# A change to a kernel

A Trainium2 kernel in raw Bass for eight cores. Each change is traced through the code before it is run; then its result is given, and at the end why.

## The inputs

From the reference program:

~~~python
kernel_name = 'mk_seq_preln_d1_jaxref_1024_4da2b6'
~~~

The reference program's inputs, by name, type and shape, before any split over the cores:

~~~text
L0_attn_hidden_states: float32 [8, 2048, 1024]
L0_attn_Wq: float32 [1024, 1024]
L0_attn_bq: float32 [1024]
L0_attn_Wk: float32 [1024, 1024]
L0_attn_bk: float32 [1024]
L0_attn_Wv: float32 [1024, 1024]
L0_attn_bv: float32 [1024]
L0_attn_Wo: float32 [1024, 1024]
L0_attn_bo: float32 [1024]
L0_ffn_wqkv: float32 [2, 1024, 1536]
L0_ffn_q_scale: float32 [2, 64]
L0_ffn_k_scale: float32 [2, 64]
L0_ffn_wo: float32 [2, 512, 1024]
L0_ffn_ln_g: float32 [2, 1024]
L0_ffn_ln_b: float32 [2, 1024]
L0_ffn_w1: float32 [2, 1024, 5460]
L0_ffn_b1: float32 [2, 5460]
L0_ffn_w2: float32 [2, 2730, 1024]
L0_ffn_b2: float32 [2, 1024]
~~~

## The kernel

This version passes the check below. Parts that the changes do not touch are left out, as marked.

~~~python
import contextlib
import numpy as np
import ml_dtypes
import concourse.bass as bass
import concourse.mybir as mybir
from concourse.bass_utils import run_bass_kernel_spmd
F32 = mybir.dt.float32
BF16 = mybir.dt.bfloat16
AF = mybir.ActivationFunctionType
ALU = mybir.AluOpType
AX = mybir.AxisListType
BF = ml_dtypes.bfloat16
N = 2048
DM = 1024
NT = 16
# ... lines 16 to 19 left out
def _outer_rope_tables():
# ... lines 21 to 25 left out
    cos = np.zeros((N, 64), np.float64)
    sin = np.zeros((N, 64), np.float64)
    for c, pos in enumerate((f_ids, h_ids, w_ids)):
# ... lines 29 to 31 left out
        cos[:, c * 20:(c + 1) * 20] = np.concatenate([np.cos(freq), np.cos(freq)], -1)
        sin[:, c * 20:(c + 1) * 20] = np.concatenate([np.sin(freq), np.sin(freq)], -1)
    cos[:, 60:] = 1.0
    sin[:, 60:] = 0.0
# ... lines 36 to 41 left out
    return cos, sin, R
def _inner_xpos_tables():
# ... lines 44 to 52 left out
    return (np.cos(freqs) * scale, np.sin(freqs) * scale,
            np.cos(freqs) / scale, np.sin(freqs) / scale)
# ... lines 55 to 65 left out
def host_constants():
    c = {}
    both = lambda a: np.ascontiguousarray(np.concatenate([a.T, a.T], 0))
    cosO, sinO, R_O = _outer_rope_tables()
    c["cosO"] = both(cosO).astype(BF)
    c["sinO"] = both(sinO).astype(BF)
# ... lines 72 to 81 left out
def host_weights(w):
# ... lines 83 to 94 left out
    o["bv_rep"] = np.ascontiguousarray(np.broadcast_to(first_heads_first(w["L0_attn_bv"]), (128, 1024)))
# ... lines 96 to 131 left out
class Sem:
    def __init__(self, handle, table, known):
        self.handle, self.table, self.known, self.count = handle, table, known, 0
    def up(self, *key, by=1):
        self.count += by
        self.table[key] = self.count
        return self.handle, by
    def at(self, *key):
        return self.handle, self.table[key] if self.known else 1
# ... lines 141 to 151 left out
def build_program(values, known):
# ... lines 153 to 157 left out
    dconst = {nm: nc.dram_tensor("c_" + nm, list(a.shape),
# ... lines 159 to 161 left out
    wshapes = {
        "wq_t": (8, 128, 1024), "wk_t": (8, 128, 1024), "wv_r": (8, 128, 1024),
        "wo_r": (8, 128, 1024), "par": (128, 160), "bv_rep": (128, 1024), "bo_rep": (128, 1024),
# ... lines 165 to 170 left out
    dw = {nm: nc.dram_tensor(nm, list(sh), F32, kind="ExternalInput").ap()
# ... lines 172 to 181 left out
    with stack:
# ... lines 183 to 204 left out
        va = SB("va", [128, NT, 8, 3, 64], BF16, outer)
# ... lines 206 to 210 left out
        cosO = SB("cosO", [128, N], BF16, outer); sinO = SB("sinO", [128, N], BF16, outer)
# ... lines 212 to 218 left out
        b_rep = SB("b_rep", [128, 1024], F32, outer)
# ... lines 220 to 239 left out
        inner = contextlib.ExitStack()
        xfT = SB("xfT", [128, DC, 2052], F32, inner)
        xb = SB("xb", [128, DC, 2052], BF16, inner)
        tab = contextlib.ExitStack()
        cq8 = SB("cq8", [128, N], BF16, tab); sq8 = SB("sq8", [128, N], BF16, tab)
        ckb = SB("ckb", [128, N], BF16, tab); skb = SB("skb", [128, N], BF16, tab)
        tab.close()
        w1 = [SB(f"w1_{i}", [128, 1024], BF16, inner) for i in range(5)]
        x2 = [SB(f"x2_{i}", [128, 512], BF16, inner) for i in (6, 7)]
        xc = [SB(f"xc{i}", [128, 512], F32, inner) for i in range(2)]
        att = contextlib.ExitStack()
        CAi = SB("CAi", [128, 512], F32, att); CBi = SB("CBi", [128, 512], F32, att)
        rdi = SB("rdi", [128, 512], F32, att)
        qri = [SB(f"qri{i}", [128, 512], BF16, att) for i in range(2)]
        wvi_st = contextlib.ExitStack()
        wvi = SB("wvi", [128, DC, 512], BF16, wvi_st)
        wvi_st.close()
        Ei = [SB(f"Ei{i}", [128, 2, 512], BF16, att) for i in range(4)]
        att.close()
        fin = contextlib.ExitStack()
        xr = [SB(f"xr{i}", [128, 1024], F32, fin) for i in range(4)]
        fin.close()
        hn = SB("hn", [128, DC, 1024], BF16, inner)
        vst = contextlib.ExitStack()
        last = contextlib.ExitStack()
        El = [SB(f"El{i}", [128, 2, 512], BF16, last) for i in range(4)]
        CAl = SB("CAl", [128, 512], F32, last); CBl = SB("CBl", [128, 512], F32, last)
        rdl = SB("rdl", [128, 512], F32, last)
        xc += [SB(f"xc{i}", [128, 512], F32, last) for i in (2, 3)]
        last.close()
        vi = SB("vi", [128, 4, NT, 3, 64], BF16, vst)
        cxi = SB("cxi", [128, 4, N], BF16, vst)
        more = contextlib.ExitStack()
        w1 += [SB(f"w1_{i}", [128, 1024], BF16, more) for i in (5, 6)]
        more.close()
        qi1 = SB("qi1", [128, N], BF16, vst)
        wst = contextlib.ExitStack()
        qi0 = SB("qi0", [128, N], BF16, wst); ki0 = SB("ki0", [128, N], BF16, wst)
        wst.close()
        woi = SB("woi", [128, 4, 1024], BF16, vst)
        more = contextlib.ExitStack()
        w1 += [SB("w1_7", [128, 1024], BF16, more)]
        more.close()
        ki1 = SB("ki1", [128, N], BF16, vst)
        wqi = [SB(f"wqi{i}", [128, 1024], BF16, vst) for i in range(3)]
        qi = (qi0, qi1); ki = (ki0, ki1)
        vst.close()
        h2 = SB("h2", [128, NU, 1024], BF16, inner)
        w2 = [SB(f"w2_{i}", [128, 11 * 128], BF16, inner) for i in range(5)]
        gg = [SB(f"gg{i}", [128, 512], BF16, inner) for i in range(2)]
        SB("pad3", [128, 1152], BF16, inner)
        rot_st = contextlib.ExitStack()
        sqi = [SB(f"sqi{i}", [128, 512], BF16, rot_st) for i in range(2)]
        u1 = [SB(f"u1_{i}", [128, 512], F32, rot_st) for i in range(2)]
        u2 = [SB(f"u2_{i}", [128, 512], F32, rot_st) for i in range(2)]
        rn = [SB(f"rn{i}", [128, 512], F32, rot_st) for i in range(2)]
        rot_st.close()
        mu = [SB(f"mu{i}", [128, 512], F32, inner) for i in range(2)]
        rs = [SB(f"rs{i}", [128, 512], F32, inner) for i in range(2)]
        x2 = [SB(f"x2_{i}", [128, 512], BF16, inner) for i in range(6)] + x2
        inner.close()
        XS = [ctxT.bitcast(F32)[:, i, :] for i in range(8)]
        HT = lambda c, t0, w: hT[:, c, t0:t0 + w]
        XB = lambda c, t0, w: xb[:, c, t0 + (c < 4):t0 + (c < 4) + w]
        XF = lambda c, t0, w: xfT[:, c, t0 + (c < 4):t0 + (c < 4) + w]
        cst = sem("const_loaded"); idl = sem("idb_loaded"); ini = sem("memset_done"); vones = sem("va_ones")
        x_ld = ring("x_loaded", 8)
        bst = sem("row_stats"); rlv = sem("row_lnvar"); rrs = sem("row_rstd"); h_rdy = sem("h_ready")
        h_tp = sem("h_transposed"); hT_ev = sem("hT_evicted")
        wv_ld = ring("wv_loaded", 8); v_mm = sem("v_mm"); v_ev = sem("v_evicted")
        bvr = sem("bv_loaded")
        def sp_x_tile(e, t):
            if t >= 8:
                e.wait_ge(*h_rdy.at(t - 8))
            e.dma_start(XS[t % 8], x_d[t * 128:(t + 1) * 128, :]).then_inc(*x_ld[t % 8].up(t, by=16))
        def sp_ln1(e):
            sp_x_tile(e, 0)
            e.dma_start(mats, dconst["mats"]).then_inc(*idl.up("idb", by=16))
            for t in (1, 2, 3):
                sp_x_tile(e, t)
# ... lines 320 to 340 stand in the diff
                e.wait_ge(*h_rdy.at(t - 2) if ph == 0 else h0_rdy.at(t - 2))
            for i in range(2):
                e.bn_stats(bns[:, t % 2, i * 6:(i + 1) * 6],
                           src[:, i * 512:(i + 1) * 512]).then_inc(*bst.up(ph, t, i))
            e.wait_ge(*bst.at(ph, t, 1))
            e.bn_aggr(bnm[:, t % 2, :], bns[:, t % 2, :]).then_inc(*bst.up(ph, t))
            e.wait_ge(*bst.at(ph, t))
            e.tensor_scalar(nmean[:, t % 2:t % 2 + 1], bnm[:, t % 2, 0:1], -1.0, None, ALU.mult,
                            ALU.bypass).then_inc(*bst.up(ph, t, "neg"))
        def act_row_rstd(e, ph, t):
            e.wait_ge(*bst.at(ph, t))
            e.activation(lnv[:, t % 2:t % 2 + 1], bnm[:, t % 2, 1:2], AF.Ln,
                         bias=eps5).then_inc(*rlv.up(ph, t))
            e.wait_ge(*rlv.at(ph, t))
            i = t % 2
            e.activation(rstd[:, i:i + 1], lnv[:, i:i + 1], AF.Exp, scale=-0.5).then_inc(*rrs.up(ph, t))
            e.wait_ge(*bst.at(ph, t, "neg"))
            e.wait_ge(*rrs.at(ph, t))
            e.activation(nmr[:, i:i + 1], rstd[:, i:i + 1], AF.Identity,
                         scale=nmean[:, i:i + 1]).then_inc(*rrs.up(ph, t, "mean"))
            e.wait_ge(*rrs.at(ph, t, "mean"))
        def dve_ln1(e):
            e.memset(ones, 1.0).then_inc(*ini.up("ones"))
# ... lines 364 to 370 stand in the diff
                s, r = divmod(t - 6, 4)
                for j in (2 * s, 2 * s + 1):
                    if r == 0 and 0 <= s < 4:
                        dve_qk_raw(e, 0, j)
                    elif r == 1 and 0 <= s < 4:
# ... lines 376 to 387 stand in the diff
            pairs = lambda a: a.rearrange("p (a d) -> p a d", a=8)
            e.tensor_tensor(va[:, t, :, 2 * h, :], pairs(BANK[n % 4]), pairs(b_rep[:, h * 512:(h + 1) * 512]),
                            ALU.add).then_inc(*v_ev.up(n))
        def act_ln1(e):
            e.wait_ge(*ini.at("ln125"))
            e.activation(lnv[:, 0:1], eps5, AF.Ln).then_inc(*rlv.up("tables"))
            e.wait_ge(*rlv.at("tables"))
            for t in range(NT + 1):
                if t < NT:
                    i = t % 2
                    act_row_rstd(e, 0, t)
                    if t >= 2:
                        e.wait_ge(*h_tp.at(t - 2))
                    e.activation(h1[i], XS[t % 8], AF.Identity, bias=nmr[:, i:i + 1],
                                 scale=rstd[:, i:i + 1]).then_inc(*h_rdy.up(t))
                if t >= 1:
                    e.wait_ge(*h_tp.at(t - 1))
                    e.copy(hT[:, :, (t - 1) * 128:t * 128],
                           TP1[(t - 1) % 2].rearrange("p (c n) -> p c n", c=DC)).then_inc(*hT_ev.up(t - 1))
# ... lines 407 to 418 stand in the diff
                if s == 1:
                    for g in (1, 2, 3):
                        pool_wqk(e, g)
                for j in (2 * s, 2 * s + 1):
                    pool_qk_sum(e, 0, j)
                for t in range(4 * s, 4 * s + 4):
                    e.memset(va[:, t, :, 1, :], 1.0).then_inc(*vones.up(t))
            vones.up("ones", by=0)
            for c in range(DC):
                if c == 0:
                    e.wait_ge(*v_mm.at(2 * NT - 1))
                e.dma_start(wvo[:, c, :], dw["wo_r"][c]).then_inc(*wo_ld.up(c, by=16))
        def pe_v(e, n):
            t, h = V_ORDER[n]
            e.wait_ge(*hT_ev.at(t))
            if n >= 4:
                e.wait_ge(*v_ev.at(n - 4))
            for c in range(DC):
                if t == 0 and c % 2 == 0:
                    e.wait_ge(*wv_ld[4 * h + c // 2].at("wv"))
                i = e.matmul(BANK[n % 4], HT(c, t * 128, 128), wvo[:, c, h * 512:(h + 1) * 512],
                             start=c == 0, stop=c == 7)
# ... lines 441 to 449 stand in the diff
                    e.wait_ge(*h_rdy.at(t))
                    if t >= 2:
                        e.wait_ge(*hT_ev.at(t - 2))
                    for c in range(DC):
# ... lines 454 to 469 stand in the diff
        bd_q = sem("bound_qk"); bd_p = sem("bound_prod"); bd_sw = sem("bound_swap")
        bd_m = sem("bound_max"); bd_l = sem("bound_ln"); bd_e = sem("bound_exp"); bd_n = sem("bound_neg")
        wo_ld = sem("wo_loaded")
        FLB = [FL[:, 0:512], FL[:, 512:1024]]
        def wqk_of(g):
            return wqk[(g - 1) % 3] if g else wqk0
        def pool_wqk(e, g):
            for i, nm in ((0, "wq_t"), (1, "wk_t")):
                if g >= 4:
                    e.wait_ge(*qk_mm.at(g - 3, 6 + i))
                e.dma_start(wqk_of(g)[:, i, :], dw[nm][g]).then_inc(*wqk_ld[i][g % 4].up(g, by=16))
        def pe_qk_proj(e, g, j, c0, c1):
            s, i = divmod(j, 2)
            if c0 == 0:
                if j < 2:
                    e.wait_ge(*wqk_ld[i][g % 4].at(g))
                if j >= 2:
                    e.wait_ge(*qk_max.at(g, j - 2))
                elif g >= 1:
                    e.wait_ge(*qk_max.at(g - 1, j + 6))
                    e.wait_ge(*bd_m.at(g - 1))
                if g == 0:
                    e.wait_ge(*hT_ev.at(4 * s + 3))
            for c in range(c0, c1):
                m = e.matmul(FLB[i], wqk_of(g)[:, i, c * 128:(c + 1) * 128], HT(c, s * 512, 512),
                             start=c == 0, stop=c == 7)
            if c1 == 8:
                m.then_inc(*qk_mm.up(g, j))
        def dve_qk_raw(e, g, j):
            s, i = divmod(j, 2)
# ... lines 500 to 506 stand in the diff
            elif g >= 1:
                e.wait_ge(*qk_out.at(g - 1, j + 6))
            e.scalar_tensor_tensor(t1[i], FLB[i], b, cosO[:, s * 512:(s + 1) * 512], ALU.add,
                                   ALU.mult).then_inc(*qk_raw.up(g, j, 1))
        def pe_qk_rot(e, g, j):
            e.wait_ge(*qk_raw.at(g, j, 1))
            e.matmul(FLB[j % 2], R_OT, qraw[j % 2], start=True, stop=True).then_inc(*qk_rot.up(g, j))
        def dve_qk_sin(e, g, j):
            s, i = divmod(j, 2)
            e.wait_ge(*qk_rot.at(g, j))
            e.tensor_tensor(t2[i], FLB[i], sinO[:, s * 512:(s + 1) * 512],
                            ALU.mult).then_inc(*qk_sin.up(g, j))
        def pool_qk_square(e, g, j):
            i = j % 2
            e.wait_ge(*qk_raw.at(g, j, 0))
            if j >= 2:
                e.wait_ge(*qk_nrm.at(g, j - 2))
            elif g >= 1:
                e.wait_ge(*qk_nrm.at(g - 1, j + 6))
            e.tensor_tensor(sq[i], qraw[i], qraw[i], ALU.mult).then_inc(*qk_sq.up(g, j))
        def pool_qk_sum(e, g, j):
            s, i = divmod(j, 2)
            e.wait_ge(*qk_sin.at(g, j))
            if g >= 2 and j == 0:
                e.wait_ge(*sc_mm.at(g - 2, 63))
            e.tensor_tensor((qT, kT)[i][g % 2][:, s * 512:(s + 1) * 512], t1[i], t2[i],
                            ALU.add).then_inc(*qk_out.up(g, j))
        def pe_qk_norm(e, g, j):
            e.wait_ge(*qk_sin.at(g, j))
            e.wait_ge(*qk_sq.at(g, j))
            e.matmul(FLB[j % 2], hsum, sq[j % 2], start=True, stop=True).then_inc(*qk_nrm.up(g, j))
        def dve_qk_max(e, g, j):
            s, i = divmod(j, 2)
            e.wait_ge(*qk_nrm.at(g, j))
            if g >= 1 and j == 0:
                e.wait_ge(*bd_q.at(g - 1))
            e.tensor_reduce(qmax[:, 4 * i + s:4 * i + s + 1], FLB[i], AX.X,
                            ALU.max).then_inc(*qk_max.up(g, j))
        def dve_bound(e, g):
            e.wait_ge(*qk_max.at(g, 7))
            if g >= 1:
                e.wait_ge(*bd_p.at(g - 1))
            e.tensor_reduce(qk2, qmax.rearrange("p (i s) -> p i s", i=2), AX.X,
                            ALU.max).then_inc(*bd_q.up(g))
            e.wait_ge(*bd_q.at(g))
            if g >= 1:
                e.wait_ge(*bd_n.at(g - 1))
            e.tensor_tensor(pmax[:, 0:1], qk2[:, 0:1], qk2[:, 1:2], ALU.mult).then_inc(*bd_p.up(g))
            e.wait_ge(*bd_sw.at(g))
            e.tensor_tensor(pmax[:, 1:2], pmax[:, 0:1], FL[:, 0:1], ALU.max).then_inc(*bd_m.up(g))
            e.wait_ge(*bd_e.at(g))
            if g >= 2:
                e.wait_ge(*ex.at(g - 2, 63))
            e.tensor_scalar(negB[:, g % 2:g % 2 + 1], pmax[:, 3:4], -1.0, None, ALU.mult,
                            ALU.bypass).then_inc(*bd_n.up(g))
        def pe_bound(e, g):
            e.wait_ge(*bd_p.at(g))
            e.matmul(FL[:, 0:1], swap, pmax[:, 0:1], start=True, stop=True).then_inc(*bd_sw.up(g))
        def act_bound(e, g):
            e.wait_ge(*bd_m.at(g))
            e.activation(pmax[:, 2:3], pmax[:, 1:2], AF.Ln).then_inc(*bd_l.up(g))
            e.wait_ge(*bd_l.at(g))
            e.activation(pmax[:, 3:4], pmax[:, 2:3], AF.Exp, bias=ln125, scale=0.5).then_inc(*bd_e.up(g))
        sc_mm = sem("scores"); ex = sem("exp"); cx_mm = sem("ctx_mm"); cx_ev = sem("ctx_evicted")
        dn_a = sem("den_a_moved"); dn_b = sem("den_b_moved"); dn_r = sem("den_recip"); cx_out = sem("ctx_out")
        def pe_score(e, g, n):
            s, kc = divmod(n, 16)
            if g >= 1 or n >= 2:
                e.wait_ge(*ex.at(*(g, n - 2) if n >= 2 else (g - 1, n + 62)))
            if n == 0:
                e.wait_ge(*qk_out.at(g, 7))
            for h in range(2):
                p = slice(64 * h, 64 * h + 64)
                m = e.matmul(SC[n % 2][:, h * 512:(h + 1) * 512], kT[g % 2][p, kc * 128:(kc + 1) * 128],
                             qT[g % 2][p, s * 512:(s + 1) * 512], start=True, stop=True)
            m.then_inc(*sc_mm.up(g, n))
        def v_ones(v, t, g, h):
            return v[:, t, g, h:h + 2, :].rearrange("p a d -> p (a d)")
        def pe_ctx(e, g, n):
            s, kc = divmod(n, 16)
# ... lines 587 to 594 left out
        def pe_outer(e):
            e.wait_ge(*v_ev.at(2 * NT - 1))
            e.wait_ge(*vones.at("ones"))
            for g in range(DC):
                for n in range(64):
                    pe_score(e, g, n)
                    if g + 1 < DC:
# ... lines 602 to 609 left out
                        if n == 63:
                            pe_bound(e, g + 1)
# ... lines 612 to 632 left out
        def sp_den(e, g, s):
# ... lines 634 to 637 left out
            e.dma_start(lden[0:64, :], CA[64:128, :]).then_inc(*dn_a.up(g, s, by=16))
            e.wait_ge(*cx_ev.at(g, s, 1))
            e.dma_start(lden[64:128, :], CB[0:64, :]).then_inc(*dn_b.up(g, s, by=16))
# ... lines 641 to 657 left out
        def dve_outer(e):
            for g in range(DC):
# ... lines 660 to 674 left out
                if g + 1 < DC:
                    dve_bound(e, g + 1)
# ... lines 677 to 680 left out
        def pool_outer(e):
            for g in range(1, DC):
# ... lines 683 to 685 left out
                if g + 3 < DC:
                    pool_wqk(e, g + 3)
# ... lines 688 to 691 left out
        def sp_tables(e, l):
            for sb, nm in ((cq8, "cq8"), (sq8, "sq8"), (ckb, "ckb"), (skb, "skb")):
                e.dma_start(sb, dconst[nm]).then_inc(*tab_ld.up(l, by=16))
        XT = xt + [xt3]
        def sp_x_again(e, t):
# ... lines 697 to 699 left out
            e.dma_start(XT[t % 4], x_d[t * 128:(t + 1) * 128, :]).then_inc(*xo_ld[t % 4].up(t, by=16))
        def sp_oproj(e):
            e.wait_ge(*v_ev.at(2 * NT - 1))
            e.dma_start(b_rep, dw["bo_rep"]).then_inc(*bor.up("bo", by=16))
# ... lines 704 to 712 left out
            for t in range(NT):
                if 4 <= t + 3 < NT:
                    sp_x_again(e, t + 3)
                e.wait_ge(*x1.at(t, 1))
                e.dma_start(x1s_d[t * 128:(t + 1) * 128, :], XT[t % 4]).then_inc(*x1_st[t % 4].up(t, by=16))
        def pool_x_bo(e, t):
            e.wait_ge(*xo_ld[t % 4].at(t))
            e.tensor_tensor(XT[t % 4], XT[t % 4], b_rep, ALU.add).then_inc(*xbo.up(t))
        def pool_oproj(e):
# ... lines 722 to 731 left out
            for t in range(1, NT + 3):
                if 4 <= t < NT:
# ... lines 734 to 738 left out
        def pe_oproj(e):
            for t in range(NT + 2):
                if t < NT:
# ... lines 742 to 762 left out
        def dve_oproj(e):
            for t in range(NT):
# ... lines 765 to 772 left out
        def act_oproj(e):
            for t in range(NT + 2):
                if t < NT:
# ... lines 776 to 797 left out
        def dve_inner_bound(e):
            e.wait_ge(*cst.at("all"))
# ... lines 800 to 806 left out
            e.scalar_tensor_tensor(negBi, smax[:, 0:4:2], -8.0, smax[:, 1:4:2], ALU.mult,
                                   ALU.mult).then_inc(*nbi.up("all"))
        def pool_wvi(e, l):
            for c in range(DC):
                e.dma_start(wvi[:, c, :], dw["wv_i"][l, c]).then_inc(*wvi_ld.up(l, by=16))
        def pool_wqi(e, l, h):
# ... lines 813 to 816 left out
            e.dma_start(wqi[slot], dw["wqkv_qk"][l, 4 * i + p]).then_inc(*wqi_ld[slot].up(l, h, by=16))
        def pool_woi(e, l):
            e.wait_ge(*si_mm.at(l, 53))
            for p in range(4):
                e.dma_start(woi[:, p, :], dw["wo_i"][l, p]).then_inc(*woi_ld.up(l, by=16))
        def pe_vi(e, l, t):
            if l == 0:
                if t == 0:
                    e.wait_ge(*x1.at(NT - 1, 1))
# ... lines 826 to 847 left out
        def pe_qi_proj(e, l, p, j, c0, c1):
            s, i = divmod(j, 2)
            before = prev_pair(l, p, j)
            if c0 == 0:
                if j < 2:
                    e.wait_ge(*wqi_ld[(8 * l + j % 2 + 2 * p) % 3].at(l, 2 * p + i))
                    if p == 0:
                        e.wait_ge(*(w2_add.at(l - 1, 1, 7, 1) if l else xf_ev.at(NT - 1, 1)))
# ... lines 856 to 977 left out
        def pe_iscore(e, l, M):
# ... lines 979 to 981 left out
            else:
                e.wait_ge(*vi_evA.at(l, NT - 2))
                e.wait_ge(*vi_evB.at(l, NT - 1))
# ... lines 985 to 994 left out
        def act_iexp(e, l, M):
            p, m, s, parts, width = unit(M)
            if M == 0:
                e.wait_ge(*nbi.at("all"))
# ... lines 999 to 1002 left out
        def pool_mask(e, l, M):
# ... lines 1004 to 1008 left out
            for k, (w, b) in enumerate(blocks):
# ... lines 1010 to 1012 left out
            msk.up(l, M, by=0)
        def pe_ictx(e, l, M):
# ... lines 1015 to 1018 left out
            for k, (kc, q0, n, col, w) in enumerate(parts):
# ... lines 1020 to 1336 left out
        def pool_w1(e, l, ms, k):
# ... lines 1338 to 1345 left out
            src = dw["w1l_t"][l, 0] if u == NU - 1 else dw[("w1a_t", "w1g_t")[i]][l, u]
            e.dma_start(w1[w1_slot(ms, k)], src).then_inc(*w1_sem(ms, k).up("w1", l, ms, k, by=16))
        def pool_w2(e, l, ms, k):
# ... lines 1349 to 1357 left out
            e.dma_start(w2[slot], dw["w2_t"][l, gq][:, hb * 1408:(hb + 1) * 1408]).then_inc(
                *w2_ld[slot].up(l, ms, k, by=16))
# ... lines 1360 to 1437 left out
        def pe_ffn_out(e, l, ms):
            for gq in range(DC):
# ... lines 1440 to 1460 left out
                w2_mm.up(l, ms, gq, by=0)
# ... lines 1462 to 1505 left out
        def sp_final(e):
            e.wait_ge(*f_a.at(1, 1, NU - 1, 1))
            for t in range(NT + 2):
                if t < NT:
                    if t >= 4:
                        e.wait_ge(*o_st[t % 4].at(t - 4))
                    e.dma_start(xr[t % 4], x1s_d[t * 128:(t + 1) * 128, :]).then_inc(*xr_ld[t % 4].up(t, by=16))
                if t >= 2:
                    e.wait_ge(*f_o.at(t - 2, 1))
                    e.dma_start(out_d[(t - 2) * 128:(t - 1) * 128, :],
                                xr[(t - 2) % 4]).then_inc(*o_st[(t - 2) % 4].up(t - 2, by=16))
            for t in range(NT - 4, NT):
                e.wait_ge(*o_st[t % 4].at(t))
        def pe_final(e):
            for t in range(NT):
# ... lines 1521 to 1529 left out
        def dve_final(e):
            for t in range(NT):
# ... lines 1532 to 1620 left out
~~~

## The check

Each version is built for the chip and then run in the instruction-level simulator with its race detector on. The run must end, and the outputs must be finite and agree with the reference within bounds. A version can fail by a data race, a semaphore race, a deadlock, NaN or inf, wrong values, a read of memory that it has not written, or a refusal by the build. The simulator fills memory that was never written with NaN and refuses most reads of bytes that still belong to an earlier tile.

## Change 1, to the kernel above

~~~diff
--- before.py
+++ after.py
@@ -320,21 +320,22 @@
             e.wait_ge(*h_rdy.at(0))
             sp_x_tile(e, 4)
             e.dma_start(par, dw["par"]).then_inc(*cst.up("par", by=16))
+            e.dma_start(cosO, dconst["cosO"]).then_inc(*cst.up("cos", by=16))
             e.wait_ge(*h_rdy.at(1))
-            e.dma_start(b_rep, dw["bv_rep"]).then_inc(*bvr.up("bv", by=16))
+            sp_x_tile(e, 5)
+            e.dma_start(sinO, dconst["sinO"]).then_inc(*cst.up("tables", by=16))
             e.wait_ge(*h_rdy.at(2))
-            sp_x_tile(e, 5)
-            e.dma_start(cosO, dconst["cosO"]).then_inc(*cst.up("cos", by=16))
+            sp_x_tile(e, 6)
             e.wait_ge(*h_rdy.at(3))
-            sp_x_tile(e, 6)
-            e.dma_start(sinO, dconst["sinO"]).then_inc(*cst.up("sin", by=16))
             sp_x_tile(e, 7)
+            for t in range(8, NT):
+                sp_x_tile(e, t)
+                if t == 11:
+                    e.dma_start(b_rep, dw["bv_rep"]).then_inc(*bvr.up("bv", by=16))
             e.dma_start(matsf, dconst["matsf"]).then_inc(*cst.up("matsf", by=16))
             e.dma_start(qks, dw["qks_rep"]).then_inc(*cst.up("all", by=16))
-            for t in range(8, NT):
-                sp_x_tile(e, t)
-        V_ORDER = ([(t, 0) for t in range(4)] + [(t, 1) for t in range(4)]
-                   + [(t, h) for t in range(4, NT) for h in range(2)])
+        V_ORDER = [(t, h) for t in range(NT) for h in range(2)]
+        V_LAG = 11
         V_STEP = {th: n for n, th in enumerate(V_ORDER)}
         def dve_row_stats(e, ph, t, src):
             if t >= 2:
@@ -364,7 +365,7 @@
             e.memset(eps5, 1e-5).then_inc(*ini.up("eps5"))
             e.memset(eps18, 1e-18).then_inc(*ini.up("eps18"))
             e.memset(ln125, float(np.log(0.125))).then_inc(*ini.up("ln125"))
-            for t in range(NT + 5):
+            for t in range(NT + V_LAG + 2):
                 if t < NT:
                     e.wait_ge(*x_ld[t % 8].at(t))
                     dve_row_stats(e, 0, t, XS[t % 8])
@@ -376,12 +377,14 @@
                         dve_qk_sin(e, 0, j)
                     elif r == 2 and 0 <= s < 4:
                         dve_qk_max(e, 0, j)
-                if 5 <= t < NT + 5:
-                    if t == 5:
+                n = 2 * (t - V_LAG - 2)
+                if n >= 0:
+                    if n == 0:
                         e.wait_ge(*bvr.at("bv"))
-                    dve_v_evict(e, 2 * t - 10)
-                    dve_v_evict(e, 2 * t - 9)
-            dve_bound(e, 0)
+                    dve_v_evict(e, n)
+                    dve_v_evict(e, n + 1)
+                if t == NT + 6:
+                    dve_bound(e, 0)
         def dve_v_evict(e, n):
             t, h = V_ORDER[n]
             e.wait_ge(*v_mm.at(n))
@@ -407,12 +410,13 @@
             act_bound(e, 0)
         TP1 = [BANK[4].bitcast(BF16), BANK[5].bitcast(BF16)]
         def pool_ln1(e):
+            pool_wqk(e, 0)
+            e.wait_ge(*h_rdy.at(3))
             for h in range(2):
                 for c in range(0, DC, 2):
                     e.dma_start(wvo[:, c:c + 2, h * 512:(h + 1) * 512],
                                 dw["wv_r"][c:c + 2, :, h * 512:(h + 1) * 512].rearrange("c p n -> p c n")
                                 ).then_inc(*wv_ld[4 * h + c // 2].up("wv", by=16))
-            pool_wqk(e, 0)
             for s in range(4):
                 for j in (2 * s, 2 * s + 1):
                     pool_qk_square(e, 0, j)
@@ -441,9 +445,9 @@
             i.then_inc(*v_mm.up(n))
         def pe_ln1(e):
             e.wait_ge(*idl.at("idb"))
-            for t in range(NT + 4):
+            for t in range(NT + V_LAG):
                 s, r = divmod(t - 4, 4)
-                if r == 3 and s >= 0:
+                if r == 3 and 0 <= s < 4:
                     for j in (2 * s, 2 * s + 1):
                         pe_qk_norm(e, 0, j)
                 if t < NT:
@@ -454,16 +458,18 @@
                         i = e.transpose(TP1[t % 2][:, c * 128:(c + 1) * 128],
                                         h1[t % 2][:, c * 128:(c + 1) * 128], idb)
                     i.then_inc(*h_tp.up(t))
-                if 3 <= t < NT + 3:
-                    pe_v(e, 2 * t - 6)
-                    pe_v(e, 2 * t - 5)
+                n = 2 * (t - V_LAG)
+                if n >= 0:
+                    pe_v(e, n)
+                    pe_v(e, n + 1)
                 if 0 <= s < 4:
                     for j in (2 * s, 2 * s + 1):
                         if r == 0:
                             pe_qk_proj(e, 0, j, 0, 8)
                         elif r == 1:
                             pe_qk_rot(e, 0, j)
-            pe_bound(e, 0)
+                if t == NT + 7:
+                    pe_bound(e, 0)
         wqk_ld = [ring("wq_loaded", 4), ring("wk_loaded", 4)]
         qk_mm = sem("qk_mm"); qk_raw = sem("qk_raw"); qk_rot = sem("qk_rot"); qk_sin = sem("qk_sin")
         qk_sq = sem("qk_squared"); qk_nrm = sem("qk_norm"); qk_max = sem("qk_max"); qk_out = sem("qk_out")
@@ -500,7 +506,7 @@
             b = (bq_sb, bk_sb)[i][:, g:g + 1]
             e.wait_ge(*qk_mm.at(g, j))
             if g == 0 and j == 0:
-                e.wait_ge(*cst.at("all"))
+                e.wait_ge(*cst.at("tables"))
             e.tensor_scalar(qraw[i], FLB[i], b, None, ALU.add, ALU.bypass).then_inc(*qk_raw.up(g, j, 0))
             if j >= 2:
                 e.wait_ge(*qk_out.at(g, j - 2))
~~~

### Trace

1. The hunks, in order.
 - SP prologue: `par`, `cosO`, `sinO` move up under semaphore `cst`. `sinO` takes the key "tables". `b_rep` moves behind x tile 11, and `matsf` and `qks` move behind tile 15. `V_ORDER` becomes plain (t, h), and `V_LAG = 11` is new.
 - DVE loop: `range(NT + V_LAG + 2)`.
 - DVE evictions: `n = 2 * (t - V_LAG - 2)`. `dve_bound(e, 0)` moves inside the loop at `t == NT + 6`.
 - Pool: `pool_wqk(e, 0)` goes first, then a wait on `h_rdy.at(3)`, then the `wvo` loads.
 - PE loop: `range(NT + V_LAG)`, with the norm guarded by `0 <= s < 4`.
 - PE V projection: `n = 2 * (t - V_LAG)`, banks `BANK[n % 4]`. `pe_bound(e, 0)` moves inside at `t == NT + 7`.
 - `dve_qk_raw`: waits for `cst.at("tables")` instead of "all".

2. The `cst` count. Taking the printed increments, "par" is 16, "cos" 32, "tables" 48, "matsf" 64 and "all" 80. Can `matsf` or `qks` increments meet the wait for 48 while one of the first three is still in flight? The Trainium skill, on why a DMA increments its semaphore by 16, warns that a later DMA's partial increments can fill an earlier count.
 - `matsf` is issued after `sp_x_tile(e, 15)`, which waits for `h_rdy.at(7)`.
 - The DVE wait for 48 sits in `dve_qk_raw(e, 0, 0)`, at DVE t = 6 (`divmod(0, 4)` = (0, 0)).
 - Row statistics of tile 7 come later on DVE, and `h_rdy` 7 needs them through `act_row_rstd`.
 So the wait has passed before `matsf` is issued. No semaphore race here.

3. SP's x tiles. Tile 8 reuses `XS[0]` after `h_rdy.at(0)`, and tile 15 reuses `XS[7]` after `h_rdy.at(7)`. The prologue waits on `h_rdy` 0 to 3 need of SP's loads only x tiles 0 to 3 and `mats`, issued before them. DVE t = 8 waits for `x_ld` of tile 8, whose SP wait is on `h_rdy` 0, long past. No cycle.

4. `b_rep`. It is issued after tile 11, hence after `h_rdy.at(3)`. DVE waits for `bvr.at("bv")` before eviction 0, at t = 13. That wait covers the first read.

5. Pool. `pool_wqk(e, 0)` has no waits for g = 0. The wait on `h_rdy.at(3)` needs ACT, DVE and PE work on tiles 0 to 3, none of which needs `wvo` any longer, since the first `pe_v` is at PE t = 11. PE t = 4 needs `wqk_ld`, issued before the wait, and `hT_ev.at(3)`. This closes. `pe_v` waits on `wv_ld` for t == 0 in both halves (n = 0 and 1), which together cover all eight semaphores.

6. The QK pipeline for g = 0.
 - PE projects s at t = 4 + 4s, rotates one trip later, and computes the norm at t = 7 + 4s.
 - DVE does raw at t = 6 + 4s, sin at 7 + 4s and max at 8 + 4s.
 - First trips: PE t = 4 projects j = 0, 1. PE t = 5 waits for `qk_raw`, given at DVE t = 6, whose row statistics need `h_rdy.at(4)`. PE's transposes 4 and 5 stand before that rotation, so this runs.
 - PE t = 8 waits for `qk_max.at(0, 0)`, from DVE t = 8, which needs the norm of PE t = 7.
 - The last norm is at PE t = 19, and the last max at DVE t = 20.
 `dve_bound` at DVE t = 22 therefore finds `qk_max.at(0, 7)` reachable.

7. V projection, first and middle trips.
 - PE t = 11 runs n = 0, 1 and t = 12 runs n = 2, 3, with no `v_ev` wait.
 - PE t = 13 runs n = 4, 5 and waits for `v_ev.at(0)` and `v_ev.at(1)`. DVE evicts n = 0, 1 at t = 13, from `2 * (13 - 13)`.
 - DVE t = 13 row statistics need `h_rdy.at(11)`, which needs PE transposes up to 9.
 - PE t = 14 runs n = 6, 7 against evictions 2, 3 of DVE t = 14.
 So PE trip t always needs the evictions of the same DVE trip t. At t = 22, PE runs n = 22, 23 and needs evictions 18, 19, which DVE makes at t = 22. This closes so far.

8. The bound, at the join of these two loops. Can PE reach `pe_bound(e, 0)` while DVE stands inside `dve_bound(e, 0)`?
 - DVE t = 22 (`NT + 6`): evicts n = 18 and 19, then enters `dve_bound`. It makes `bd_q` and `bd_p`, then executes `e.wait_ge(*bd_sw.at(g))`.
 - `bd_sw` for g = 0 is raised only by `pe_bound(e, 0)`, at the end of PE t = 23 (`NT + 7`).
 - Before that, PE t = 23 computes `n = 2 * (23 - 11)` = 24 and calls `pe_v(e, 24)`. That executes `if n >= 4: e.wait_ge(*v_ev.at(n - 4))`, that is `v_ev.at(20)`.
 - `v_ev` is raised once per eviction in order, so eviction 20 brings it to 21. After DVE t = 22 it stands at 20.
 - Eviction 20 is made at DVE t = 23, from `2 * (23 - 13)` = 20, which comes after `dve_bound` returns.

9. Can anything else break this? `v_ev` is incremented in `dve_v_evict` only, as far as the printed lines go, and the DVE instruction stream cannot pass its own wait. PE cannot reach `pe_bound` before `pe_v(e, 24)`, since the call stands later in the same trip. DVE waits for PE's `bd_sw`, and PE waits for DVE's 21st `v_ev`. The cycle involves no DMA timing and holds on every schedule.

10. Remaining place: `swap`. `pe_bound` multiplies by `swap` after only `bd_p`. The old DVE wait for "all" ordered `matsf` ahead of it, and the new wait for "tables" does not. Which constant tensor holds `swap` is left out, so a race there stays possible but unproved. It would in any case be reached only at `pe_bound(e, 0)`, which is never executed.

11. Weighing. The `cst` wait, the x ring, `b_rep` and the Pool reorder all close. The possible unordered read of `swap` lies behind the stopped instruction. The certain fault is the two-engine cycle at DVE t = 22 and PE t = 23, so the forecast is that the run stops with DVE waiting on `bound_swap` and PE waiting on `v_evicted`.

Verdict before the run: it deadlocks (chance of passing: 3 in 100).

### Result

The version deadlocked.

~~~text
DeadlockException: Deadlock detected!
simulate(): machine quiescent with 5 timeline(s) still parked — deadlock:
  Core 0: DVE waits for PE, PE waits for DVE.
  Core 0: DVE is stuck at I-13823 (EventSemaphore, just before kernel.py:562): bound_swap (Sem147) is 0 and must be >= 1. PE I-590 (Matmult, kernel.py:570) would add 1, but comes 20 instructions after I-570, where PE is stuck; 7 more instructions would add to it.
  Core 0: PE is stuck at I-570 (EventSemaphore, just before kernel.py:443): v_evicted (Sem127) is 20 and must be >= 21. DVE I-13828 (TensorTensor, kernel.py:392) would add 1, but comes 5 instructions after I-13823, where DVE is stuck; 11 more instructions would add to it.
  Core 0: ACT is stuck at I-17608 (EventSemaphore, just before kernel.py:573): bound_max (Sem148) is 0 and must be >= 1. DVE I-13824 (TensorTensor, kernel.py:562) would add 1, but comes 1 instruction after I-13823, where DVE is stuck; 7 more instructions would add to it.
  Core 0: PL is stuck at I-20668 (EventSemaphore, just before kernel.py:434): v_mm (Sem126) is 24 and must be >= 32. PE I-578 (Matmult, kernel.py:443) would add 1, but comes 8 instructions after I-570, where PE is stuck; 7 more instructions would add to it.
  Core 0: SP is stuck at I-22591 (EventSemaphore, just before kernel.py:709): v_evicted (Sem127) is 20 and must be >= 32. DVE I-13828 (TensorTensor, kernel.py:392) would add 1, but comes 5 instructions after I-13823, where DVE is stuck; 11 more instructions would add to it.
~~~

## Trying a fix

Step 8 found it: DVE holds bound_swap at 0 inside dve_bound while PE needs v_evicted 21 and has 20. PE must call pe_bound one trip earlier, at NT + 6. Step 10's swap, likely in matsf, also lost its order; pe_bound must wait for "all".

~~~diff
--- before.py
+++ after.py
@@ -469,5 +469,5 @@
                         elif r == 1:
                             pe_qk_rot(e, 0, j)
-                if t == NT + 7:
+                if t == NT + 6:
                     pe_bound(e, 0)
         wqk_ld = [ring("wq_loaded", 4), ring("wk_loaded", 4)]
@@ -568,4 +568,6 @@
         def pe_bound(e, g):
             e.wait_ge(*bd_p.at(g))
+            if g == 0:
+                e.wait_ge(*cst.at("all"))
             e.matmul(FL[:, 0:1], swap, pmax[:, 0:1], start=True, stop=True).then_inc(*bd_sw.up(g))
         def act_bound(e, g):
~~~

PE trip 22 needs evictions 18 and 19, which DVE makes before its bound, so bound_swap is raised and DVE goes on to eviction 20. The wait for "all" expects 80, the full count, and SP issues matsf and qks after h_rdy 7, without needing PE's later trips. The remaining risk is a left-out reader of a constant that relied on the old wait, or a fault in later phases. Chance of passing: 86 in 100.

The patched version passed the check.

The run confirms that the two hunks pass together; the patched version was not run on a chip. The patch cures the cycle and keeps both bound calls inside their loops. "PE must call pe_bound one trip earlier" is too strong: moving DVE's `dve_bound(e, 0)` to `t == NT + 7` would also break the cycle. The wait for "all" guesses at left-out lines, was not tested alone, and may be more order than needed.

## Why change 1 failed

A wait inside a pipelined loop holds back every later increment of its engine. The call that answers it therefore has to stand, on the other engine, before any wait for those later increments. This follows from the code, where each engine runs its stream in order. Before change 1 both bound calls stood after their loops, so no eviction waited behind them.

A chip would hang as well, since the waits are in the program; not run.

The trace in hindsight. The forecast was right. Step 8 decided it, and step 9 closes the cycle; both hold as counted.

One detail of step 1 is false: `par` does not move, since its line is unchanged context in the diff; only `cosO` and `sinO` move up. Nothing later rests on it.

Step 10 rested on left-out lines, as it says: which tensor holds `swap` is not printed. Neither run settles that doubt. In the failing version `pe_bound` was never reached, and the patched version waits for `cst.at("all")` in front of the multiply, so an unordered read of `swap` was never tried.

To carry over. When a call that waits on another engine is moved within either engine's stream, write out what each engine does before and after its side of the call. Check that neither engine, before it issues the increment that the other waits for, needs an increment that the other issues only after that wait.
